# A change to a kernel

A Trainium2 kernel in raw Bass. Each change is traced through the code before it is run; then its result is given, and at the end why.

## The inputs

The reference program's inputs, by name, type and shape:

~~~text
x: float32 [2, 64, 96, 96]
L0_conv_n1_g: float32 [64]
L0_conv_n1_b: float32 [64]
L0_conv_w3: float32 [64, 1, 3, 3]
L0_conv_b3: float32 [64]
L0_conv_w5: float32 [64, 1, 5, 5]
L0_conv_b5: float32 [64]
L0_conv_w7: float32 [64, 1, 7, 7]
L0_conv_b7: float32 [64]
L0_conv_gate_w: float32 [64, 64]
L0_conv_gate_b: float32 [64]
L0_conv_proj_w: float32 [64, 64]
L0_conv_proj_b: float32 [64]
L0_conv_n2_g: float32 [64]
L0_conv_n2_b: float32 [64]
L0_conv_q_w: float32 [64, 64]
L0_conv_q_b: float32 [64]
L0_conv_k_w: float32 [64, 64]
L0_conv_k_b: float32 [64]
L0_conv_v_w: float32 [64, 64]
L0_conv_v_b: float32 [64]
~~~

## The kernel

This version passes the check below. Parts that the changes do not touch are left out, as marked.

~~~python
from contextlib import ExitStack
import numpy as np
import concourse.bass as bass
from concourse import mybir
F32 = mybir.dt.float32
F16 = mybir.dt.float16
ALU = mybir.AluOpType
ACT = mybir.ActivationFunctionType
AX = mybir.AxisListType
RMAX = bass.bass_isa.ReduceOp.max
B, C, H, W = 2, 64, 96, 96
P = 128
N = H * W
# ... lines 14 to 16 left out
CH = 512
HCH = CH // 2
NCH = NHALF // CH
NBLK = N // CH
NPAIR = N // (2 * P)
NQT = CH // P
NVIS = NQT * NCH
GP = 4
NG = NPAIR // GP
NSLOT = 12
H_ACT, H_DVE = 2, 3
KW = 7
PAD = KW // 2
# ... lines 30 to 34 left out
GROUPS, COLS = 4, 4
NK = C // GROUPS
NSET = NK // COLS
WN = WINDOWS * W
TAP_COLS = NK * KW
BAND_ROWS = 4
# ... lines 41 to 51 stand in the diff
ROUNDING = 1.0 + 2.0 ** -10
ONE = 2.0 ** 14
M_ROW = 1.0 / (ONE * 64)
def program(nc, x, x_rows, conv_w, per_row, per_channel, matrices, matrices_t, out):
    with ExitStack() as ctx:
        def sb(name, shape, dt=F32):
            return ctx.enter_context(nc.sbuf_tensor(name, shape, dt))
        def sem(name):
            return ctx.enter_context(nc.semaphore(name))
        def flat(t):
            return t.rearrange("p a b -> p (a b)")
        f_dram = nc.dram_tensor("f_scratch", (B, C, N), F32, kind="Internal").ap()
        ident = sb("ident", [P, P])
        ident16 = sb("ident16", [P, P], F16)
        ones = sb("ones", [P, P])
# ... lines 67 to 70 left out
        core = sb("core", [P, P])
# ... lines 72 to 79 left out
        N_XR, N_BANDS = B * NK * WINDOWS * XW, TAP_COLS * WROWS
        N_E, N_Q = NSLOT * 2 * CH, NHALF
        arena = sb("arena", [P, N_E + 2 * N_Q + NHALF])
        xr = arena[:, 0:N_XR].rearrange("p (b k w x) -> p b k w x", b=B, k=NK, w=WINDOWS)
        bands = arena[:, N_XR:N_XR + N_BANDS].rearrange("p (m r) -> p m r", r=WROWS)
        E = arena[:, 0:N_E].rearrange("p (t s c) -> p t s c", s=NSLOT, t=2)
# ... lines 86 to 90 left out
        N_QS = 2 * 3 * CH // 2
        QS = arena2[:, 0:N_QS].bitcast(F16).rearrange("p (s k c) -> p s k c", s=2, k=3)
        accA = arena2[:, N_QS:N_QS + 2 * CH].rearrange("p (s c) -> p s c", s=2)
        accB = arena2[:, N_QS + 2 * CH:N_QS + 3 * CH]
# ... lines 95 to 105 left out
        aff1 = sb("aff1", [P, B, 2, NK])
        aff = sb("aff", [P, 2])
        spread = sb("spread", [P, 2])
        reach = sb("reach", [P, 2])
        mean_abs = sb("mean_abs", [P, 1])
        grec = sb("grec", [P, 1])
# ... lines 112 to 127 stand in the diff
        V = vals[:].rearrange("p (t h c) -> p t h c", h=2, c=C)
        T = E[:, 0, 0:4, :]
        gs = E[:, 1, 0:4, :]
        QH, QL, KH, KL = QQ[:, 0, :], QQ[:, 1, :], KK[:, 0, :], KK[:, 1, :]
        ps = ctx.enter_context(nc.psum_tensor("ps", [P, 8, CH], F32))
        S_BANK, MX_BANK, ACC_BANK = 0, 4, 6
        SUM_BANK = MX_BANK
        GS_PAIRS = 4
        STAT_BANK = 3
# ... lines 137 to 141 left out
        xr_in = [[sem(f"xr_in{b}{q}") for q in range(NSET)] for b in range(B)]
# ... lines 143 to 164 left out
        norm_done = sem("norm_done")
# ... lines 166 to 173 left out
        proj_ready = sem("proj_ready")
        x1_ready = sem("x1_ready")
# ... lines 176 to 188 left out
        v_out = sem("v_out")
        mx_ready = sem("mx_ready")
        mx_free = sem("mx_free")
# ... lines 192 to 198 stand in the diff
        pv_free = sem("pv_free")
        adda_free = sem("adda_free")
        addb_free = sem("addb_free")
        accb_out = sem("accb_out")
        dumped = [sem("dumped0"), sem("dumped1")]
        sum_ready = sem("sum_ready")
# ... lines 205 to 214 stand in the diff
        QK_CHUNKS = [(0, 0)] + [(1, c) for c in range(NCH)] + [(0, c) for c in range(1, NCH)]
        ITEMS = QK_CHUNKS + [(2, g) for g in range(NCH)]
        LOOK = 3
        LATE = 2
        ITEM_BANK = (2, 3, 6)
# ... lines 220 to 226 left out
        def blk(b, j):
            return NBLK * b + j
        def slot_of(par, p):
            return (NPAIR * par + p) % NSLOT
        def is_seeded(b, p):
            return b in SEEDED and p % 2 == 1 and p >= 3
        SEEDS = sum(is_seeded(SEEDED[0], p) for p in range(NPAIR))
        def seeds_before(b, j, p):
# ... lines 235 to 242 stand in the diff
            def load_x(b):
                for h in (0, 1):
                    sp.dma_start(xs[C * h:C * h + C, :], x[b, :, h * NHALF:(h + 1) * NHALF]).then_inc(x_ready, 16)
            def load_rows(b):
                for q in range(NSET):
                    at = slice(COLS * q, COLS * q + COLS)
                    sp.dma_start(xr[:, b, at, :, :], x_rows[b, :, at, :, :]).then_inc(xr_in[b][q], 16)
# ... lines 250 to 257 left out
            def get_convolved(b, q):
                for half in (0, 1):
                    sp.dma_start(f[C * half + q:C * half + C:NSET, :], f_dram[b, q:C:NSET, half * NHALF:(half + 1) * NHALF]
# ... lines 261 to 269 left out
            for h in (0, 1):
                at = slice(C * h, C * h + C)
                sp.dma_start(wT[at, :, at], matrices_t[:, :, :]).then_inc(mat_in, 16)
                sp.dma_start(wnat[at, :, at], matrices[:, :, :]).then_inc(nat_in, 16)
# ... lines 274 to 304 left out
            def attend(b, i, par, store, queries=True, max_queries=True):
# ... lines 306 to 309 left out
                if queries:
                    if not (b == 0 and par == 0 and isinstance(i, int) and i == 0):
                        sp.wait_ge(s_ready, NPAIR * n)
# ... lines 313 to 316 left out
                if not (b == 0 and isinstance(i, int) and i == 0):
                    sp.wait_ge(o_ready, n)
                for h in (1, 0):
                    sp.dma_start(xst[C * h:C * h + C, par, :], x1[C * par:C * par + C, bass.ds(here + h * HCH, HCH)]
                                 ).then_inc(xst_ready[par], 16)
                if store:
                    store_out(b, i - 1, before, par)
            def store_out(b, i, at, par):
                sp.wait_ge(o_ready, blk(b, 2 * i + par) + 2)
# ... lines 326 to 328 left out
            for b in range(B):
# ... lines 330 to 347 left out
                store_out(b, NCH - 1, (NCH - 1) * CH, 0)
                store_out(b, NCH - 1, (NCH - 1) * CH, 1)
            for par in (0, 1):
                sp.wait_ge(o_stored[par], 32 * (B * NBLK // 2 + 1))
        @block.gpsimd
        def _(pool):
            band = shifts[0:K_ROWS, :, :]
            nc.gpsimd.memset(band, 0.0).then_inc(pool_step, 1)
            nc.gpsimd.memset(ident[:], 0.0).then_inc(pool_step, 1)
            nc.gpsimd.memset(ones[:], 1.0).then_inc(const_ready, 1)
            nc.gpsimd.memset(flat(wT[:]), 0.0).then_inc(const_ready, 1)
            nc.gpsimd.memset(flat(wnat), 0.0).then_inc(const_ready, 1)
# ... lines 360 to 370 left out
            nc.gpsimd.affine_select(out=ident[:], in_=ident[:], compare_op=ALU.not_equal, fill=1.0, base=0,
                                    pattern=[[-1, P]], channel_multiplier=1).then_inc(const_ready, 1)
            nc.gpsimd.memset(one16[:], ONE).then_inc(const_ready, 1)
            nc.gpsimd.sem_inc(adda_free, NSLOT)
# ... lines 375 to 377 left out
            for k in range(NSET):
                for e, w in enumerate((0, WINDOWS - 1)):
                    pool.wait_ge(rows_scaled, NK + COLS * (k + 1))
                    at = xr[:, 1, COLS * k:COLS * k + COLS, w, PAD:PAD + W]
                    nc.gpsimd.tensor_tensor(at, at, edges[:, e:e + 1].unsqueeze(2).to_broadcast([P, COLS, W]), ALU.mult
                                            ).then_inc(xr_ready, 1)
            def add_a(n, p):
                e = E[:, 0, slot_of(n % 2, p), :]
                pool.wait_ge(e_ready, NPAIR * n + p + 2)
                pool.wait_ge(adda_free, NSLOT + NPAIR * n + p)
# ... lines 388 to 432 stand in the diff
                    at = f[:, c * CH:(c + 1) * CH]
                    nc.gpsimd.tensor_tensor(at, at, gs[:, c % 3, :], ALU.mult).then_inc(fg_ready, 1)
                pool.wait_ge(spread_ready, b + 1)
                nc.gpsimd.partition_all_reduce(reach[:], spread[:], P, RMAX).then_inc(reach_ready, 1)
                for c, (which, chunk) in enumerate(QK_CHUNKS):
                    n = 2 * NCH * b + c
                    cols = slice(chunk * CH, (chunk + 1) * CH)
                    hi, lo = ((QH, QL), (KH, KL))[which]
                    pool.wait_ge(t_ready, n + 1)
                    pool.wait_ge(hi_ready, n + 1)
                    nc.gpsimd.tensor_tensor(lo[:, cols], T[:, c % 4, :], hi[:, cols], ALU.subtract).then_inc(lo_ready, 1)
# ... lines 444 to 450 stand in the diff
            def exponentials(n, p):
                m = NPAIR * n + p
                buf = p % 2
                act.wait_ge(s_ready, m + 1)
                act.wait_ge(pv_free, m + 1)
                act.wait_ge(adda_free, m + 1)
                if m >= NSLOT:
                    was, q = divmod(m - NSLOT, NPAIR)
                    b, j = divmod(was, NBLK)
                    if j < LASTS:
                        act.wait_ge(dumped[q // 2 % 2], dumps_before(b, j, q // 2) + 16)
                    else:
                        act.wait_ge(addb_free, NPAIR * b + q + 1)
                nc.scalar.activation(E[:, :, slot_of(n % 2, p), :],
                                     ps[:, S_BANK + 2 * buf:S_BANK + 2 * buf + 2, :],
                                     ACT.Exp, scale=bnd[:, 6:7]).then_inc(e_ready, 1)
# ... lines 467 to 483 stand in the diff
                    act.wait_ge(mb_ready, n)
                nc.scalar.activation(negm[:], m4[:].unsqueeze(2).to_broadcast([P, NQT, P]), ACT.Copy, scale=-M_ROW
                                     ).then_inc(nm_ready, 1)
            def place_maxima(n):
                act.wait_ge(mb_ready, n + 1)
# ... lines 489 to 498 stand in the diff
                    exponentials(n, p)
                    if p == ROW_SUMS + 3 and j:
                        copy_row_sums(n - 1, S_BANK)
                    if p + 2 < NPAIR and is_seeded(b, p + 2):
# ... lines 503 to 510 stand in the diff
                        place_maxima(n + 1)
            def root(n):
                act.wait_ge(var_ready, n + 1)
                nc.scalar.activation(var[:, 1:2], var[:, 0:1], ACT.Sqrt).then_inc(root_ready, 1)
            def scale_rows(b, k):
                at = xr[:, b, k, :, PAD:PAD + W]
                nc.scalar.activation(at, at, ACT.Identity, bias=aff1[:, b, 1, k:k + 1], scale=aff1[:, b, 0, k:k + 1]
                                     ).then_inc(rows_scaled, 1)
            def take_bands(i):
                act.wait_ge(bands_ps, i + 1)
                nc.scalar.activation(bands[:, :, BAND_ROWS * i:BAND_ROWS * i + BAND_ROWS].rearrange("p m r -> p r m"),
                                     ps[:, i, 0:BAND_ROWS * TAP_COLS].rearrange("p (r m) -> p r m", r=BAND_ROWS), ACT.Copy
# ... lines 523 to 525 left out
            for b in range(B):
# ... lines 527 to 530 left out
            for b in range(B):
                if b:
                    act.wait_ge(adda_free, NSLOT + pair0(b, 0) - GS_PAIRS)
                    act.wait_ge(addb_free, NPAIR * b - GS_PAIRS)
                for c in range(NCH):
                    n = NCH * b + c
                    act.wait_ge(gate_ready, n + 1)
                    if c >= 3:
                        act.wait_ge(fg_ready, n - 2)
                    nc.scalar.activation(gs[:, c % 3, :], ps[:, c % 2, :], ACT.Sigmoid,
# ... lines 541 to 549 stand in the diff
                    act.wait_ge(f_out[BESIDE % 2], 16 * COLS * (BESIDE // 2))
                    nc.scalar.activation(evac[:, BESIDE % 2, :, :], ps[:, 4:8, 0:WN], ACT.Copy).then_inc(conv_out, 1)
                act.wait_ge(x1_spread, b + 1)
                nc.scalar.activation(spread[:, 1:2], spread[:, 1:2], ACT.Sqrt).then_inc(spread_ready, 1)
                root(B + b)
                act.wait_ge(aff_ready, B + b + 1)
                for c in range(H_ACT):
                    nc.scalar.activation(f[:, c * CH:(c + 1) * CH], x1[:, c * CH:(c + 1) * CH], ACT.Identity, bias=aff[:, 1:2],
                                         scale=aff[:, 0:1]).then_inc(h_act, 1)
                act.wait_ge(scale_ready, b + 1)
                for i, (which, chunk) in enumerate(ITEMS):
                    bank = ITEM_BANK[i % 3]
                    if i == len(ITEMS) - 1:
                        widen_maxima(blk(b, 0))
                    if which == 2:
                        act.wait_ge(v_ps, NCH * b + chunk + 1)
                        nc.scalar.activation(vals[:, chunk * CH:(chunk + 1) * CH], ps[:, bank, :], ACT.Copy).then_inc(v_out, 1)
                    else:
# ... lines 568 to 572 left out
                        nc.scalar.activation((QH, KH)[which][:, chunk * CH:(chunk + 1) * CH], ps[:, bank, :], ACT.Identity,
                                             bias=plus, scale=by).then_inc(hi_ready, 1)
                        nc.scalar.activation(T[:, i % 4, :], ps[:, bank, :], ACT.Identity,
                                             bias=plus, scale=by).then_inc(t_ready, 1)
                place_maxima(blk(b, 0))
                for j in range(NBLK):
# ... lines 579 to 585 stand in the diff
            def chain(ins):
                steps[0] += 1
                ins.then_inc(dve_step, 1)
                dve.wait_ge(dve_step, steps[0])
            dve.sem_inc(o_ready, 1)
            dve.sem_inc(mx_free, 1)
            def row_masks():
                chain(nc.vector.tensor_reduce(fold[:], ident[:].rearrange("p (g i) -> p i g", g=GROUPS), AX.X, ALU.add))
                nc.vector.tensor_reduce(edges[:, 0:1], fold[:, 0:PAD], AX.X, ALU.add)
                nc.vector.tensor_reduce(edges[:, 1:2], fold[:, WROWS + PAD:WIN], AX.X, ALU.add)
                chain(nc.vector.tensor_reduce(edges[:, 2:3], fold[:, PAD:PAD + WROWS], AX.X, ALU.add))
                chain(nc.vector.tensor_scalar(edges[:, 0:2], edges[:, 0:2], -1.0, 1.0, ALU.mult, ALU.add))
                nc.vector.tensor_scalar(core[:], ones[:], edges[:, 2:3], None, ALU.mult).then_inc(core_ready, 1)
            def joint_kernel():
                dve.wait_ge(cw_in, 16)
                r = slice(0, K_ROWS)
                chain(nc.vector.tensor_tensor(wsum[r, :], wraw[r, 0, :], wraw[r, 1, :], ALU.add))
                nc.vector.tensor_tensor(wsum[r, :], wsum[r, :], wraw[r, 2, :], ALU.add).then_inc(wsum_ready, 1)
            def weight_norms():
                dve.wait_ge(nat_in, 32)
                dve.wait_ge(prm_in, 16)
                for k in (0, 1):
                    nc.vector.tensor_reduce(wstat[:, k:k + 1], wnat[:, k, :], AX.X, ALU.add,
# ... lines 609 to 614 left out
            def moments(n, share, gamma=None):
                bank = STAT1_BANK[n] if n < B else STAT_BANK
                dve.wait_ge(st_ps, 2 * n + 1)
                chain(nc.vector.tensor_scalar(tot[:], ps[:, bank, 0:2], share, None, ALU.mult))
                chain(nc.vector.tensor_tensor(dev[:, 0:1], mv[:, 0:1], tot[:, 0:1], ALU.subtract))
                nc.vector.tensor_tensor(dev[:, 1:2], dev[:, 0:1], dev[:, 0:1], ALU.mult).then_inc(st_in, 1)
                nc.vector.tensor_reduce(mean_abs[:], tot[:, 0:1], AX.X, ALU.max, apply_absolute_value=True)
                chain(nc.vector.tensor_scalar(tot[:, 0:1], tot[:, 0:1], -1.0, None, ALU.mult))
                dve.wait_ge(st_ps, 2 * n + 2)
                chain(nc.vector.scalar_tensor_tensor(out=tot[:, 1:2], in0=ps[:, bank, 2:3], scalar=share,
                                                     in1=tot[:, 1:2], op0=ALU.mult, op1=ALU.add))
                nc.vector.tensor_scalar(var[:, 0:1], tot[:, 1:2], EPS, None, ALU.add).then_inc(var_ready, 1)
                dve.wait_ge(root_ready, n + 1)
                chain(nc.vector.reciprocal(tot[:, 1:2], var[:, 1:2]))
# ... lines 629 to 636 left out
            def norm(n, gamma, beta):
                moments(n, 1.0 / P, gamma)
                nc.vector.scalar_tensor_tensor(out=aff[:, 1:2], in0=aff[:, 0:1], scalar=tot[:, 0:1], in1=prm[:, beta:beta + 1],
                                               op0=ALU.mult, op1=ALU.add).then_inc(aff_ready, 1)
            def row_stats(b):
# ... lines 642 to 646 left out
                nc.vector.bn_aggr(mv[:], flat(bn1[:])).then_inc(st_in, 1)
            def row_norm(b):
                dve.wait_ge(rowp_in, 16)
                moments(b, 1.0 / H)
                chain(nc.vector.tensor_scalar(aff1[:, b, 0, :], rowp[:, 0, :], tot[:, 1:2], None, ALU.mult))
                nc.vector.scalar_tensor_tensor(out=aff1[:, b, 1, :], in0=aff1[:, b, 0, :], scalar=tot[:, 0:1],
                                               in1=rowp[:, 1, :], op0=ALU.mult, op1=ALU.add).then_inc(aff_ready, 1)
            def mask_rows(k):
                dve.wait_ge(rows_scaled, COLS * (k + 1))
                for e, w in enumerate((0, WINDOWS - 1)):
                    at = xr[:, 0, COLS * k:COLS * k + COLS, w, PAD:PAD + W]
                    nc.vector.tensor_scalar(at, at, edges[:, e:e + 1], None, ALU.mult).then_inc(xr_ready, 1)
            def take_convolved(s):
# ... lines 660 to 662 left out
                nc.vector.tensor_copy(evac[:, s % 2, :, :], ps[:, conv_bank(s):conv_bank(s) + 4, 0:WN]).then_inc(conv_out, 1)
            def reduce_max(m, v, bank=MX_BANK):
# ... lines 665 to 667 left out
                nc.vector.reduce_max(flat(mxp[:])[:, v:v + 1], flat(ps[:, bank:bank + 2, :]), AX.X).then_inc(mx_free, 1)
# ... lines 669 to 673 left out
            def add_b(b, n, p):
                e = E[:, 1, slot_of(n % 2, p), :]
                dve.wait_ge(e_ready, NPAIR * n + p + 2)
                if p == 1:
                    nc.vector.tensor_tensor(ps[:, SUM_BANK, :], E[:, 1, slot_of(n % 2, 0), :], e, ALU.add).then_inc(addb_free, 2)
# ... lines 679 to 698 stand in the diff
                    dve.wait_ge(norm_done, n)
                at = slice(k * HCH // RECS, (k + 1) * HCH // RECS)
                nc.vector.reciprocal(rec[:, at], rsum[:, at]).then_inc(rec_ready, 1)
# ... lines 702 to 717 stand in the diff
                dve.wait_ge(norm_done, n + 1)
                dve.wait_ge(xst_ready[j % 2], done + 32)
                dve.wait_ge(o_stored[j % 2], done + 32)
                nc.vector.scalar_tensor_tensor(out=ot[:, j % 2, :], in0=pvt[:], scalar=prm[:, VB:VB + 1],
# ... lines 722 to 729 stand in the diff
                            if j:
                                reduce_max(NVIS * (n + 1) + AHEAD + p, AHEAD + p)
                            else:
                                v = p + p // 8
                                reduce_max(NVIS * (n + 1) + v, v)
# ... lines 735 to 760 stand in the diff
                mask_rows(k)
            row_stats(1)
            take_convolved(0)
            row_norm(1)
            nc.vector.tensor_copy(ident16[:], ident[:]).then_inc(const_ready, 1)
# ... lines 766 to 768 left out
            for b in range(B):
                def x1_stats(c):
                    dve.wait_ge(x1_ready, NCH * b + c + 1)
                    at = x1[:, c * CH:(c + 1) * CH]
                    nc.vector.bn_stats(bn[:, c, :], at).then_inc(bn_done, 1)
                for c in range(NCH):
                    n = NCH * b + c
# ... lines 776 to 781 stand in the diff
                                                   op1=ALU.add).then_inc(x1_ready, 1)
                    if c:
# ... lines 784 to 798 stand in the diff
                nc.vector.tensor_reduce(spread[:, 1:2], flat(bn[:])[:, 2:NCH * 6:3], AX.X, ALU.max).then_inc(x1_spread, 1)
                norm(B + b, G2, B2)
                def normalize_x1(first, last):
                    at = slice(first * CH, last * CH)
                    nc.vector.tensor_scalar(f[:, at], x1[:, at], aff[:, 0:1], aff[:, 1:2], ALU.mult, ALU.add).then_inc(h_dve, 1)
                dve.wait_ge(aff_ready, B + b + 1)
# ... lines 805 to 807 left out
                chain(nc.vector.scalar_tensor_tensor(out=bnd[:, 0:1], in0=reach[:, 0:1], scalar=mean_abs[:], in1=reach[:, 1:2],
                                                     op0=ALU.add, op1=ALU.add))
                chain(nc.vector.scalar_tensor_tensor(out=bnd[:, 0:1], in0=bnd[:, 0:1], scalar=tot[:, 1:2], in1=wmax[:, 4:5],
                                                     op0=ALU.mult, op1=ALU.mult))
                chain(nc.vector.tensor_tensor(bnd[:, 1:2], bnd[:, 0:1], wmax[:, 5:6], ALU.add))
                chain(nc.vector.scalar_tensor_tensor(out=bnd[:, 2:4], in0=wmax[:, 0:2], scalar=bnd[:, 1:2],
                                                     in1=wmax[:, 2:4], op0=ALU.mult, op1=ALU.add))
                chain(nc.vector.tensor_scalar(bnd[:, 2:4], bnd[:, 2:4], 1e-12, ROUNDING / QK_TOP, ALU.max, ALU.mult))
                chain(nc.vector.reciprocal(bnd[:, 4:6], bnd[:, 2:4]))
                nc.vector.tensor_tensor(bnd[:, 7:9], bnd[:, 4:6], prm[:, QB:QB + 2], ALU.mult).then_inc(scale_ready, 1)
                chain(nc.vector.tensor_tensor(bnd[:, 6:7], bnd[:, 2:3], bnd[:, 3:4], ALU.mult))
                chain(nc.vector.tensor_scalar(bnd[:, 6:7], bnd[:, 6:7], C ** -0.5, None, ALU.mult))
# ... lines 820 to 822 left out
                for c in range(NVIS):
                    kc, qt = divmod(c, NQT)
                    reduce_max(NVIS * blk(b, 0) + c, NCH * qt + kc, FIRST_MX[c % 2])
                maxima(blk(b, 0))
                for j in range(NBLK):
# ... lines 828 to 838 stand in the diff
            pe.sem_inc(pv_free, NSLOT)
            def stats(n, of, bank=STAT_BANK, between=None):
                pe.wait_ge(st_in, n + 1)
                nc.tensor.matmul(ps[:, bank, 0:2], of[:], mv[:], start=True, stop=True).then_inc(st_ps, 1)
# ... lines 843 to 845 left out
                nc.tensor.matmul(ps[:, bank, 2:3], of[:], dev[:, 1:2], start=True, stop=True).then_inc(st_ps, 1)
            def scores(par, p, peers, seeds=None):
                if peers is not None:
                    pe.wait_ge(e_ready, peers + 1)
                keys = slice(p * P, (p + 1) * P)
                terms = ((KH[:, keys], 0), (KL[:, keys], 0), (KH[:, keys], 1), (one16[:], 2))
                if seeds is not None:
                    pe.wait_ge(seeded, seeds)
                    terms = terms[:3]
                for k, (of, part) in enumerate(terms):
                    for t in (0, 1):
                        rows = slice(C * t, C * t + C)
                        for h in (0, 1):
                            cols = slice(C * h, C * h + C)
                            a = nc.tensor.matmul(ps[cols, S_BANK + 2 * (p % 2) + t, :], of[rows, cols], QS[rows, par, part, :],
# ... lines 861 to 863 left out
            def weigh(par, p, n):
                pe.wait_ge(e_ready, n + 2)
                for t in (0, 1):
                    for r in (0, 1):
                        rows = slice(C * r, C * r + C)
                        a = nc.tensor.matmul(ps[C * t:C * t + C, ACC_BANK + r, :], V[rows, p, t, :],
                                             E[rows, t, slot_of(par, p), :], start=(p == 0), stop=(p == NPAIR - 1),
                                             skip_group_check=True)
                a.then_inc(pv_free, 1)
            def max_scores(half, qt, kc, m, bank=MX_BANK):
                for t in (0, 1):
                    rows = slice(C * t, C * t + C)
                    for h in (0, 1):
                        a = nc.tensor.matmul(ps[C * h:C * h + C, bank + t, :], QM[rows, half, qt * P + C * h:qt * P + C * h + C],
                                             KH[rows, kc * CH:(kc + 1) * CH], start=True, stop=True)
                a.then_inc(mx_ready, 1)
            def spread_maxima(n):
                pe.wait_ge(nm_ready, n + 1)
                for q in range(NQT):
                    for h in (0, 1):
                        a = nc.tensor.matmul(ps[C * h:C * h + C, S_BANK, q * P:(q + 1) * P], negm[:, q, 0:C], ident16[:],
# ... lines 885 to 905 stand in the diff
                n0 = pair0(b, j)
                staged = (b * NCH + i + par + 1) * 64
                max_staged = (b * NCH + i + par + 1) * 32
                ahead_staged = (b * NCH + i + 2) * 32
                def visit(p):
                    if p < NPAIR - AHEAD:
# ... lines 912 to 915 left out
                    elif looks == 2:
                        v = p - (NPAIR - AHEAD)
                        pe.wait_ge(mx_free, NVIS * (n + 2) + v + 1)
                        max_scores(par, v // NCH, v % NCH, NVIS * (n + 2) + v)
                for p in range(0, NPAIR, 2):
                    if p == 0 and looks:
                        pe.wait_ge(qm_in[1 - par], max_staged)
                    if p == NPAIR - AHEAD and looks == 2:
                        pe.wait_ge(qm_in[par], ahead_staged)
                    visit(p)
                    if p + 2 < NPAIR:
                        if p == ROW_SUMS + 2 and not first:
                            pe.wait_ge(rs_copied, n)
                        scores(par, p + 2, n0 + p + 1)
                        scores(par, p + 3, n0 + p + 2, seeds_before(b, j, p + 4) if is_seeded(b, p + 3) else None)
                    elif looks:
                        pe.wait_ge(m_ready, n + 2)
# ... lines 933 to 936 left out
                    if p == 0 and not first:
                        pe.wait_ge(acc_free, n)
# ... lines 939 to 945 stand in the diff
                    if first and looks and p < NPAIR - AHEAD and p % 8 == 6:
                        v = p + 1 + p // 8 + 1
# ... lines 948 to 952 left out
            for i in range(BAND_GROUPS):
                for k in range(BAND_ROWS):
                    for g in range(GROUPS):
                        a = nc.tensor.matmul(ps[GRP * g:GRP * g + GRP, i, k * TAP_COLS:(k + 1) * TAP_COLS],
# ... lines 957 to 959 left out
            for bank in (BAND_GROUPS, BAND_GROUPS + 1):
                nc.tensor.matmul(ps[:, bank, 0:GROUPS * TAP_COLS], shifts[0:K_ROWS, 0:P // GRP, :].rearrange("p r i -> p (r i)"),
# ... lines 962 to 965 left out
            def convolve(b, q, taps=range(KW)):
# ... lines 967 to 971 left out
                for dx in taps:
                    for g in range(GROUPS):
                        rows = slice(GRP * g, GRP * g + GRP)
                        for h in range(COLS):
                            k = COLS * q + h
                            a = nc.tensor.matmul(
                                ps[GRP * h:GRP * h + WROWS, conv_bank(s) + g, 0:WN].rearrange("p (w x) -> p w x", x=W),
# ... lines 979 to 987 left out
            convolve(0, 2)
            convolve(0, 3)
# ... lines 990 to 995 stand in the diff
                if b:
                    pe.wait_ge(e_ready, pair0(b, 0) + 1)
                def gate(c):
# ... lines 999 to 1001 left out
                    nc.tensor.matmul(ps[:, c % 2, :], wT[:, WG, :], f[:, c * CH:(c + 1) * CH], start=True,
                                     stop=True).then_inc(gate_ready, 1)
# ... lines 1004 to 1015 stand in the diff
                    nc.tensor.matmul(ps[:, PROJ_BANK + c % 2, :], wT[:, WP, :], f[:, c * CH:(c + 1) * CH], start=True,
                                     stop=True).then_inc(proj_ready, 1)
                    if b == 0 and c < KW:
                        convolve(1, NSET - 2, (c,))
                if b == 0:
                    convolve(1, NSET - 1, range(0, 3))
                    stats(2 * (B + b), ones, between=lambda: convolve(1, NSET - 1, (3,)))
                    convolve(1, NSET - 1, range(4, KW))
                else:
                    stats(2 * (B + b), ones)
                def block0_maxima(c):
                    kc, qt = divmod(c, NQT)
                    if c == 0:
                        pe.wait_ge(qm_in[0], 32 * (NCH * b + 1))
                    if qt == 0:
                        pe.wait_ge(hi_ready, 2 * NCH * b + kc + 2)
# ... lines 1032 to 1038 stand in the diff
                    if i >= 3:
                        if ITEMS[i - 3][0] == 2:
                            pe.wait_ge(v_out, NCH * b + ITEMS[i - 3][1] + 1)
                        else:
                            pe.wait_ge(t_ready, 2 * NCH * b + i - 2)
                    bank = ITEM_BANK[i % 3]
                    if which == 2:
                        for q in range(NQT):
                            t = NQT * chunk + q
                            a = nc.tensor.matmul(ps[:, bank, q * P:(q + 1) * P], f[:, t * P:(t + 1) * P], wT[:, WV, :],
                                                 start=True, stop=True)
                        a.then_inc(v_ps, 1)
                    else:
# ... lines 1052 to 1055 left out
                        nc.tensor.matmul(ps[:, bank, :], wT[:, WQ + which, :], f[:, chunk * CH:(chunk + 1) * CH], start=True,
# ... lines 1057 to 1059 left out
                spread_maxima(blk(b, 0))
                pe.wait_ge(qs_in[0], 64 * (NCH * b + 1))
                pe.wait_ge(v_out, NCH * (b + 1))
                pe.wait_ge(m_ready, blk(b, 0) + 1)
# ... lines 1064 to 1073 left out
            row_sums_of_parts(B * NBLK - 1, MX_BANK + 1)
# ... lines 1075 to 1090 left out
        to = first - (WROWS * w - PAD)
# ... lines 1092 to 1114 left out
~~~

## The check

Each version is built for the chip and then run in the instruction-level simulator with its race detector on. The run must end, and the outputs must be finite and agree with the reference within bounds. A version can fail by a data race, a semaphore race, a deadlock, NaN or inf, wrong values, a read of memory that it has not written, or a refusal by the build. The simulator fills memory that was never written with NaN and refuses most reads of bytes that still belong to an earlier tile.

## Change 1, to the kernel above

~~~diff
--- before.py
+++ after.py
@@ -41,11 +41,11 @@
 BAND_GROUPS = WROWS // BAND_ROWS
 K_ROWS = KW + 1
 AHEAD = 4
-ROW_SUMS = 12
+ROW_SUMS = 18
 LASTS = NBLK - 1
-DUMP_AFTER = (8, 9, 11, 12, 14, 15, 17, 18, 20, 21, 23, 25, 27, 29, 31, 33, 35, 35)
-NDUMP = len(DUMP_AFTER)
-DUMPS_SUMMED = 6
+NDUMP = NPAIR // 2
+FOLD_AFTER = (5, 8, 11)
+NFOLD = len(FOLD_AFTER)
 RECS = 8
 SEEDED = (0, 1)
 QK_TOP = 2.0 ** 14
@@ -112,16 +112,16 @@
         bnd = sb("bnd", [P, 10])
         one16 = sb("one16", [P, P], F16)
         QM = sb("QM", [P, 2, CH], F16)
-        mseed = sb("mseed", [P, 2, CH])
         mxp = sb("mxp", [P, NQT, NCH])
         m4 = sb("m4", [P, NQT])
         negm = sb("negm", [P, NQT, P], F16)
         accS = sb("accS", [P, CH])
-        accD = sb("accD", [P, 2, 2 * CH])
+        accD = sb("accD", [P, 2, 2, 2 * CH])
         pvc = sb("pvc", [P, 2, HCH])
-        pvx = sb("pvx", [P, HCH])
         pvt = sb("pvt", [P, HCH])
-        rsum = sb("rsum", [P, HCH])
+        fin = sb("fin", [P, 2, HCH])
+        rsum, pvs = fin[:, 0, :], fin[:, 1, :]
+        twice = sb("twice", [P, C])
         rec = sb("rec", [P, HCH])
         xst = sb("xst", [P, 2, HCH])
         ot = sb("ot", [P, 2, HCH])
@@ -192,7 +192,6 @@
         nm_ready = sem("nm_ready")
         mb_ready = sem("mb_ready")
         m_ready = sem("m_ready")
-        mseed_ready = sem("mseed_ready")
         seeded = sem("seeded")
         s_ready = sem("s_ready")
         e_ready = sem("e_ready")
@@ -205,10 +204,10 @@
         rs_ready = sem("rs_ready")
         rs_copied = sem("rs_copied")
         rec_ready = sem("rec_ready")
-        pv_summed = sem("pv_summed")
+        folded = sem("folded")
         acc_copied = sem("acc_copied")
         acc_free = sem("acc_free")
-        pv_turned = sem("pv_turned")
+        twice_ready = sem("twice_ready")
         xst_ready = [sem("xst_ready0"), sem("xst_ready1")]
         o_ready = sem("o_ready")
         o_stored = [sem("o_stored0"), sem("o_stored1")]
@@ -235,8 +234,12 @@
             return SEEDS * (NBLK * SEEDED.index(b) + j) + sum(is_seeded(b, q) for q in range(p))
         def pair0(b, j):
             return NPAIR * blk(b, j)
+        def dumped_block(b, j):
+            return LASTS * b + j
         def dumps_before(b, j, g):
-            return 16 * (NDUMP // 2 * (LASTS * b + j) + g // 2)
+            return 16 * (NDUMP // 2 * dumped_block(b, j) + g // 2)
+        def folds_before(d, i):
+            return 16 * (NFOLD * d + i)
         block = ctx.enter_context(nc.Block())
         @block.sync
         def _(sp):
@@ -388,45 +391,57 @@
                 nc.gpsimd.tensor_tensor(accA[:, n % 2, :], accA[:, n % 2, :], e, ALU.add).then_inc(adda_free, 1)
             def first_a(n):
                 pool.wait_ge(e_ready, NPAIR * n + 3)
+                if n >= 2:
+                    pool.wait_ge(rs_ready, n - 1)
                 nc.gpsimd.tensor_tensor(accA[:, n % 2, :], E[:, 0, slot_of(n % 2, 0), :], E[:, 0, slot_of(n % 2, 1), :],
                                         ALU.add).then_inc(adda_free, 2)
             def dump(b, j, g):
-                n, k = blk(b, j), g % 2
+                n, k, d = blk(b, j), g % 2, dumped_block(b, j)
                 at = slot_of(n % 2, 2 * g)
                 pool.wait_ge(e_ready, NPAIR * n + 2 * g + 3)
                 if g >= 2:
                     pool.wait_ge(dumped[k], dumps_before(b, j, g))
-                    pool.dma_start(accD[:, k, :], E[:, 1, at:at + 2, :].rearrange("p s c -> p (s c)"), accum_op=ALU.add
+                    pool.dma_start(accD[:, d % 2, k, :], E[:, 1, at:at + 2, :].rearrange("p s c -> p (s c)"), accum_op=ALU.add
                                    ).then_inc(dumped[k], 16)
                 else:
-                    if n:
-                        pool.wait_ge(accb_out, n)
-                    pool.dma_start(accD[:, k, :], E[:, 1, at:at + 2, :].rearrange("p s c -> p (s c)")).then_inc(dumped[k], 16)
-            def total(n):
+                    if d:
+                        pool.wait_ge(dumped[k], dumps_before(b, j, g))
+                    if d >= 2:
+                        pool.wait_ge(folded, folds_before(d - 1, 0))
+                    pool.dma_start(accD[:, d % 2, k, :], E[:, 1, at:at + 2, :].rearrange("p s c -> p (s c)")
+                                   ).then_inc(dumped[k], 16)
+            def fold_dumps(b, j, i):
+                n, d = blk(b, j), dumped_block(b, j)
+                if i == 0:
+                    for k in (0, 1):
+                        pool.wait_ge(dumped[k], dumps_before(b, j + 1, 0))
+                    pool.dma_start(accD[:, d % 2, 0, :], accD[:, d % 2, 1, :], accum_op=ALU.add).then_inc(folded, 16)
+                else:
+                    pool.wait_ge(folded, folds_before(d, i))
+                    pool.wait_ge(adda_free, NSLOT + NPAIR * (n + 1))
+                    pool.dma_start(accA[:, n % 2, :], accD[:, d % 2, 0, (i - 1) * CH:i * CH], accum_op=ALU.add
+                                   ).then_inc(folded, 16)
+            def total(b):
+                n = blk(b, LASTS)
                 pool.wait_ge(adda_free, NSLOT + NPAIR * (n + 1))
-                pool.wait_ge(accb_out, n + 1)
-                if n:
-                    pool.wait_ge(rs_ready, n)
+                pool.wait_ge(accb_out, b + 1)
                 nc.gpsimd.tensor_tensor(accS[:], accA[:, n % 2, :], accB[:], ALU.add).then_inc(sum_ready, 1)
-            def fill_source(n):
-                pool.wait_ge(m_ready, n + 1)
-                nc.gpsimd.tensor_scalar(mseed[:, n % 2, :], QS[:, n % 2, 2, :], ONE * C, None, ALU.mult).then_inc(mseed_ready, 1)
+            def normalize(n):
+                pool.wait_ge(rec_ready, RECS * (n + 1))
+                pool.wait_ge(o_ready, n + 1)
+                nc.gpsimd.tensor_tensor(pvt[:], pvs, rec[:], ALU.mult).then_inc(norm_done, 1)
             def attend(b, j):
                 n = blk(b, j)
-                fill_source(n)
                 first_a(n)
-                for p in range(2, NPAIR):
-                    add_a(n, p)
-                    if j < LASTS:
-                        for g in range(NDUMP):
-                            if DUMP_AFTER[g] == p:
-                                dump(b, j, g)
-                    if j and p == DUMPS_SUMMED + 2:
-                        total(n - 1)
-                    if j and p == 33:
-                        pool.wait_ge(rec_ready, RECS * n)
-                        pool.wait_ge(pv_summed, 2 * n)
-                        nc.gpsimd.tensor_tensor(pvt[:], pvt[:], rec[:], ALU.mult).then_inc(norm_done, 1)
+                for p in range(1, NPAIR):
+                    if p > 1:
+                        add_a(n, p)
+                    if j < LASTS and p % 2:
+                        dump(b, j, p // 2)
+                    if j and p in FOLD_AFTER:
+                        fold_dumps(b, j - 1, FOLD_AFTER.index(p))
+                    if j and p == 31:
+                        normalize(n - 1)
             for b in range(B):
                 for c in range(NCH):
                     pool.wait_ge(sig_ready, NCH * b + c + 1)
@@ -444,7 +459,7 @@
                 for j in range(NBLK):
                     attend(b, j)
                 if b + 1 < B:
-                    total(blk(b, NBLK - 1))
+                    total(b)
         @block.scalar
         def _(act):
             act.sem_inc(e_ready, 1)
@@ -467,17 +482,14 @@
             def move_pv(n):
                 act.wait_ge(pv_free, NSLOT + NPAIR * (n + 1))
                 if n:
-                    act.wait_ge(pv_summed, 2 * n)
+                    act.wait_ge(rs_ready, n)
                 nc.scalar.activation(flat(pvc[:]), ps[:, ACC_BANK, :], ACT.Copy).then_inc(acc_copied, 1)
-            def turn_pv(n):
-                act.wait_ge(acc_free, n + 1)
-                for h in (0, 1):
-                    nc.scalar.activation(pvx[C * h:C * h + C, :], pvc[C - C * h:2 * C - C * h, h, :], ACT.Copy).then_inc(pv_turned, 1)
             def copy_row_sums(n, bank):
                 act.wait_ge(rs_ready, n + 1)
                 if n:
                     act.wait_ge(rec_ready, RECS * n)
-                nc.scalar.activation(rsum[:], ps[:, bank, 0:HCH], ACT.Copy).then_inc(rs_copied, 1)
+                    act.wait_ge(norm_done, n)
+                nc.scalar.activation(flat(fin[:]), ps[:, bank, :], ACT.Copy).then_inc(rs_copied, 1)
             def widen_maxima(n):
                 act.wait_ge(m4_done, n + 1)
                 if n:
@@ -489,10 +501,10 @@
                 nc.scalar.activation(QS[:, n % 2, 2, :], ps[:, S_BANK, :], ACT.Copy).then_inc(m_ready, 1)
             def seed(b, j, p):
                 n = blk(b, j)
-                act.wait_ge(mseed_ready, n + 1)
+                act.wait_ge(m_ready, n + 1)
                 act.wait_ge(e_ready, NPAIR * n + p)
-                nc.scalar.activation(ps[:, S_BANK + 2:S_BANK + 4, :], mseed[:, n % 2, :].unsqueeze(1).to_broadcast([P, 2, CH]), ACT.Copy
-                                     ).then_inc(seeded, 1)
+                nc.scalar.activation(ps[:, S_BANK + 2:S_BANK + 4, :], QS[:, n % 2, 2, :].unsqueeze(1).to_broadcast([P, 2, CH]), ACT.Copy,
+                                     scale=ONE * C).then_inc(seeded, 1)
             def attend(b, j):
                 n = blk(b, j)
                 for p in range(NPAIR):
@@ -503,8 +515,6 @@
                         seed(b, j, p + 2)
                     if p == 1 and j:
                         move_pv(n - 1)
-                    if p == 4 and j:
-                        turn_pv(n - 1)
                     if p == NPAIR - 3 and j + 1 < NBLK:
                         widen_maxima(n + 1)
                     if p == NPAIR - 1 and j + 1 < NBLK:
@@ -541,9 +551,7 @@
                                          bias=prm[:, GB:GB + 1]).then_inc(sig_ready, 1)
                     if b and c == 1:
                         move_pv(blk(b, 0) - 1)
-                    if b and c == 4:
-                        turn_pv(blk(b, 0) - 1)
-                    if b and c == 3:
+                    if b and c == 6:
                         copy_row_sums(blk(b, 0) - 1, MX_BANK + 1)
                 if b == 0:
                     act.wait_ge(conv_ps, BESIDE + 1)
@@ -579,7 +587,6 @@
                     attend(b, j)
                 if b + 1 == B:
                     move_pv(blk(b, NBLK - 1))
-                    turn_pv(blk(b, NBLK - 1))
         @block.vector
         def _(dve):
             steps = [0]
@@ -679,20 +686,12 @@
                 else:
                     dve.wait_ge(addb_free, NPAIR * b + p)
                     nc.vector.tensor_tensor(ps[:, SUM_BANK, :], ps[:, SUM_BANK, :], e, ALU.add).then_inc(addb_free, 1)
-            def sum_dumps(b, j):
-                n = blk(b, j)
-                for k in (0, 1):
-                    dve.wait_ge(dumped[k], dumps_before(b, j + 1, 0))
-                chain(nc.vector.tensor_tensor(accD[:, 0, :], accD[:, 0, :], accD[:, 1, :], ALU.add))
-                if n:
-                    dve.wait_ge(sum_ready, n)
-                nc.vector.tensor_tensor(accB[:], accD[:, 0, 0:CH], accD[:, 0, CH:2 * CH], ALU.add).then_inc(accb_out, 1)
-            def sums_out(b, n):
+            def sums_out(b):
                 dve.wait_ge(addb_free, NPAIR * (b + 1))
-                if n:
-                    dve.wait_ge(sum_ready, n)
+                if b:
+                    dve.wait_ge(sum_ready, b)
                 nc.vector.tensor_copy(accB[:], ps[:, SUM_BANK, :]).then_inc(accb_out, 1)
-                dve.wait_ge(accb_out, n + 1)
+                dve.wait_ge(accb_out, b + 1)
             def reciprocals(n, k):
                 dve.wait_ge(rs_copied, n + 1)
                 if n:
@@ -702,16 +701,10 @@
             def add_pv(n):
                 dve.wait_ge(acc_copied, n + 1)
                 nc.vector.tensor_tensor(flat(pvc[:]), ps[:, ACC_BANK + 1, :], flat(pvc[:]), ALU.add).then_inc(acc_free, 1)
-            def sum_pv(n):
-                dve.wait_ge(pv_turned, 2 * (n + 1))
-                dve.wait_ge(o_ready, n + 1)
-                for h in (0, 1):
-                    at = slice(C * h, C * h + C)
-                    nc.vector.tensor_tensor(pvt[at, :], pvc[at, h, :], pvx[at, :], ALU.add).then_inc(pv_summed, 1)
             def normalize(n):
                 dve.wait_ge(rec_ready, RECS * (n + 1))
-                dve.wait_ge(pv_summed, 2 * (n + 1))
-                nc.vector.tensor_tensor(pvt[:], pvt[:], rec[:], ALU.mult).then_inc(norm_done, 1)
+                dve.wait_ge(o_ready, n + 1)
+                nc.vector.tensor_tensor(pvt[:], pvs, rec[:], ALU.mult).then_inc(norm_done, 1)
             def write_out(b, j):
                 n = blk(b, j)
                 done = (b * (NBLK // 2) + j // 2) * 32
@@ -722,8 +715,6 @@
                                                in1=xst[:, j % 2, :], op0=ALU.add, op1=ALU.add).then_inc(o_ready, 1)
             def attend(b, j):
                 n = blk(b, j)
-                if j:
-                    add_pv(n - 1)
                 for p in range(NPAIR):
                     if p < NPAIR - AHEAD:
                         if j + 1 < NBLK:
@@ -735,26 +726,25 @@
                     elif j + 2 < NBLK:
                         v = p - (NPAIR - AHEAD)
                         reduce_max(NVIS * (n + 2) + v, v)
+                    if j and p == 0:
+                        add_pv(n - 1)
                     if j == LASTS and p + 1 < NPAIR:
                         add_b(b, n, p + 1)
-                    if j and p == 10:
-                        sum_pv(n - 1)
-                    if j and p == DUMPS_SUMMED:
-                        sum_dumps(b, j - 1)
                     if j == 0 and p < NPAIR - AHEAD and p % 8 == 7:
                         reduce_max(NVIS * (n + 1) + p + p // 8 + 1, p + p // 8 + 1)
                     if p == NPAIR - AHEAD - 1 and j + 1 < NBLK:
                         maxima(n + 1)
                     if j:
-                        if ROW_SUMS + 5 <= p < ROW_SUMS + 5 + 2 * RECS and p % 2:
-                            reciprocals(n - 1, (p - ROW_SUMS - 5) // 2)
+                        if ROW_SUMS + 5 <= p < ROW_SUMS + 5 + RECS:
+                            reciprocals(n - 1, p - ROW_SUMS - 5)
                         if p == 35:
                             write_out(b, j - 1)
                 if j == LASTS:
-                    sums_out(b, n)
+                    sums_out(b)
             joint_kernel()
             dve.wait_ge(const_ready, 4)
             row_masks()
+            nc.vector.tensor_tensor(twice[:], ident[:, 0:C], ident[:, C:P], ALU.add).then_inc(twice_ready, 1)
             row_stats(0)
             row_norm(0)
             for k in range(NSET):
@@ -776,6 +766,8 @@
                     dve.wait_ge(proj_ready, n + 1)
                     if c == 0:
                         dve.wait_ge(x_ready, 32 * (b + 1))
+                    if b and c == NCH - 1:
+                        dve.wait_ge(xst_ready[LASTS % 2], 32 * (NBLK // 2) * b)
                     at = x1[:, c * CH:(c + 1) * CH]
                     nc.vector.scalar_tensor_tensor(out=at, in0=ps[:, PROJ_BANK + c % 2, :], scalar=prm[:, PB:PB + 1],
                                                    in1=xs[:, c * CH:(c + 1) * CH], op0=ALU.add,
@@ -784,15 +776,14 @@
                         x1_stats(c - 1)
                     if b and c == 2:
                         add_pv(blk(b, 0) - 1)
-                    if b and c in (4, 5):
-                        for k in range(RECS // 2 * (c - 4), RECS // 2 * (c - 3)):
+                    if b and c in (6, 7):
+                        for k in range(RECS // 2 * (c - 6), RECS // 2 * (c - 5)):
                             reciprocals(blk(b, 0) - 1, k)
-                    if b and c == 6:
-                        sum_pv(blk(b, 0) - 1)
+                    if b and c == 8:
                         normalize(blk(b, 0) - 1)
-                    if b and c == 7:
-                        write_out(b - 1, NBLK - 1)
                 x1_stats(NCH - 1)
+                if b:
+                    write_out(b - 1, NBLK - 1)
                 dve.wait_ge(bn_done, NCH * (b + 1))
                 nc.vector.bn_aggr(mv[:], flat(bn[:])).then_inc(st_in, 1)
                 nc.vector.tensor_reduce(spread[:, 0:1], flat(bn[:])[:, 1:NCH * 6:3], AX.X, ALU.max, apply_absolute_value=True)
@@ -828,11 +819,12 @@
                     attend(b, j)
             n = blk(B - 1, NBLK - 1)
             add_pv(n)
-            sum_pv(n)
             dve.wait_ge(rs_ready, n + 1)
             dve.wait_ge(norm_done, n)
             nc.vector.reciprocal(rec[:], ps[:, MX_BANK + 1, 0:HCH]).then_inc(rec_ready, RECS)
-            normalize(n)
+            dve.wait_ge(rec_ready, RECS * (n + 1))
+            dve.wait_ge(o_ready, n + 1)
+            nc.vector.tensor_tensor(pvt[:], ps[:, MX_BANK + 1, HCH:CH], rec[:], ALU.mult).then_inc(norm_done, 1)
             write_out(B - 1, NBLK - 1)
         @block.tensor
         def _(pe):
@@ -885,21 +877,32 @@
                                              start=True, stop=True)
                 a.then_inc(mb_ready, 1)
             def row_sums_of_parts(n, bank):
-                pe.wait_ge(accb_out, n + 1)
+                pe.wait_ge(accb_out, B)
                 for h in (0, 1):
                     nc.tensor.matmul(ps[C * h:C * h + C, bank, 0:HCH], ones[:, 0:C],
                                      accB[:, h * HCH:(h + 1) * HCH], start=True, stop=False)
                 pe.wait_ge(adda_free, NSLOT + NPAIR * (n + 1))
                 for h in (0, 1):
-                    a = nc.tensor.matmul(ps[C * h:C * h + C, bank, 0:HCH], ones[:, 0:C],
-                                         accA[:, n % 2, h * HCH:(h + 1) * HCH], start=False, stop=True)
+                    nc.tensor.matmul(ps[C * h:C * h + C, bank, 0:HCH], ones[:, 0:C],
+                                     accA[:, n % 2, h * HCH:(h + 1) * HCH], start=False, stop=True)
+                value_sums(n, bank)
+            def value_sums(n, bank):
+                pe.wait_ge(acc_free, n + 1)
+                for h in (0, 1):
+                    a = nc.tensor.matmul(ps[C * h:C * h + C, bank, HCH:CH], twice[:], pvc[:, h, :], start=True, stop=True)
                 a.then_inc(rs_ready, 1)
-            def row_sums(n, bank):
-                pe.wait_ge(sum_ready, n + 1)
+            def row_sums(b, j, bank):
+                n = blk(b, j)
+                if j < LASTS:
+                    pe.wait_ge(folded, folds_before(dumped_block(b, j) + 1, 0))
+                    sums = accA[:, n % 2, :]
+                else:
+                    pe.wait_ge(sum_ready, b + 1)
+                    sums = accS[:]
                 for h in (0, 1):
-                    a = nc.tensor.matmul(ps[C * h:C * h + C, bank, 0:HCH], ones[:, 0:C],
-                                         accS[:, h * HCH:(h + 1) * HCH], start=True, stop=True)
-                a.then_inc(rs_ready, 1)
+                    nc.tensor.matmul(ps[C * h:C * h + C, bank, 0:HCH], ones[:, 0:C],
+                                     sums[:, h * HCH:(h + 1) * HCH], start=True, stop=True)
+                value_sums(n, bank)
             def attend(b, i, par, first=False, looks=2):
                 j = 2 * i + par
                 n = blk(b, j)
@@ -939,7 +942,7 @@
                     weigh(par, p, n0 + p)
                     if p == ROW_SUMS and not first:
                         pe.wait_ge(e_ready, n0 + p + 4)
-                        row_sums(n - 1, S_BANK)
+                        row_sums(b, j - 1, S_BANK)
                     if p == NPAIR - 4 and looks:
                         pe.wait_ge(e_ready, n0 + p + 4)
                         spread_maxima(n + 1)
@@ -990,6 +993,7 @@
             convolve(1, 0)
             convolve(1, 1)
             pe.wait_ge(conv_out, BESIDE)
+            pe.wait_ge(twice_ready, 1)
             pe.wait_ge(mat_in, 32)
             pe.wait_ge(const_ready, 6)
             for b in range(B):
@@ -1004,12 +1008,12 @@
                 pe.wait_ge(f_in, 16 * 2 * NSET * (b + 1))
                 gate(0)
                 gate(1)
-                if b:
-                    row_sums(blk(b, 0) - 1, MX_BANK + 1)
                 for c in range(NCH):
                     n = NCH * b + c
                     if c + 2 < NCH:
                         gate(c + 2)
+                    if b and c == 4:
+                        row_sums(b - 1, LASTS, MX_BANK + 1)
                     pe.wait_ge(fg_ready, n + 1)
                     if c >= 2:
                         pe.wait_ge(x1_ready, n - 1)
@@ -1032,7 +1036,8 @@
                     if c >= 2:
                         pe.wait_ge(mx_free, NVIS * blk(b, 0) + c)
                     max_scores(0, qt, kc, NVIS * blk(b, 0) + c, FIRST_MX[c % 2])
-                pe.wait_ge(o_ready, NBLK * b + 1)
+                if b:
+                    pe.wait_ge(rs_copied, NBLK * b)
                 for i, (which, chunk) in enumerate(ITEMS):
                     if i == 2 and b == 0:
                         pe.wait_ge(conv_out, 2 * NSET)
~~~

### Trace

1. Hunks in order.
 - Constants: ROW_SUMS 12 to 18; DUMP_AFTER replaced by NDUMP = 18; FOLD_AFTER = (5, 8, 11).
 - Tensors: mseed, pvx and rsum go; accD gains a parity; fin (rsum, pvs) and twice arrive.
 - Semaphores: mseed_ready, pv_summed and pv_turned go; folded and twice_ready arrive.
 - Helpers: dumped_block, folds_before.
 - Pool: first_a waits on rs_ready; dump has parity; fold_dumps, total(b) and normalize are new or changed; fill_source goes.
 - ACT: move_pv, copy_row_sums into fin, seed from QS; turn_pv goes; batch-boundary copy at c == 6.
 - DVE: sum_dumps and sum_pv go; sums_out(b), normalize, add_pv at p == 0, reciprocals at p 23 to 30, twice, xst wait at c == 8, write_out after x1_stats, new final block.
 - PE: value_sums, row_sums(b, j, bank), twice_ready wait, row_sums at c == 4, o_ready wait replaced by rs_copied.

2. Counts: NHALF 4608, NCH 9, NBLK 18, NPAIR 36, LASTS 17. Dumps g = 0..17 fall at p = 1, 3, ..., 35, nine per parity k, matching dumps_before = 16*(9d + g//2). dumped_block gives d = 0..16 for batch 0 and 17..33 for batch 1, with no gap.

3. Can `dumped[k]` be met by the wrong increments? dump g = 0 of d = 1 waits 16*9 = 144, so all earlier k = 0 DMAs have landed. g = 4 waits 16*(9d+2), covering g = 0 and 2. Each DMA on k waits for its predecessor. By the Trainium skill's DMA page two in-flight DMAs sharing a semaphore are the danger; here at most one per semaphore is in flight. ACT's `dumps_before(...) + 16` for slot reuse therefore names exactly one DMA.

4. Does `folded` have the same property? Within d, i = 1 waits 16*(3d+1) and i = 2 waits 16*(3d+2). But i = 0 waits only on dumped. For block n' its d-1 folds belong to block n'-2; `first_a` of n' waited `rs_ready >= n'-1`, raised after row_sums(n'-2), which waited folded 48*d. So Pool is transitively behind them. Batch boundary: d = 17 folds in n' = 19, first_a waited rs_ready 18, past block 17 and so past d = 16.

5. Is accD overwritten early? dump g < 2 of d >= 2 waits `folds_before(d - 1, 0)` = 48(d-1): all folds of d-2, the same parity, are done. At d = 2 that is 48, fold set 0. The accumulating pair g >= 2 waits its own predecessor, so the read-modify-write hazard does not arise.

6. accA: the fold adds into accA[n%2] while Pool adds to the other parity in block n+1. The PE reads after 48*(d+1). first_a(n+2) waits rs_ready n+1, after that read. total(0) reads accA[1] of block 17 after adda_free 12+36*18 and accb_out 1; row_sums for LASTS waits sum_ready 1. No overlap found.

7. Value math: twice[i, c] is 1 where i mod 64 = c, so `twice` by pvc[:, h, :] gives pvc[c, h] + pvc[64+c, h] on rows 64h + c. That is what sum_pv with pvx made. All operands are F32, K = 128, output 64 by 256. DVE writes twice after const_ready 4 and row_masks; PE waits twice_ready 1.

8. Does start=True in value_sums destroy the row sums in columns 0:256 of the same bank? The Trainium skill's PSUM page says the flag clears bits, not data, over the bank and quadrants. In row_sums_of_parts the start=False matmuls precede value_sums, so no open group loses its bits.

9. Bank 0 at p = 18: PE waits e_ready n0+22, which with the initial 1 means exp 20 has read banks 0 and 1. scores(22) at loop p = 20 waits `rs_copied, n`; ACT copies at p = 21, after exp 21 on banks 2 and 3. Seeds touch only banks 2 and 3. Consistent with ROW_SUMS+2 and +3.

10. pvc and fin: move_pv(n) waits rs_ready n, the value_sums of n-1. add_pv raises acc_free, which value_sums waits. copy_row_sums(n) waits rec_ready 8n and norm_done n, so neither half of fin is still wanted. Pool's normalize has only SBUF operands; its o_ready n+1 means write_out(n-1) has read pvt.

11. Cycle at mid-block? PE visit(0), then DVE reduce_max(0), then add_pv waits ACT at p = 1, which needs the previous block's weigh. PE's acc_free wait comes after visit(0). DVE p = 23 waits ACT p = 21, which needs PE p = 18, which needs folds at Pool p = 11. Pool p = 31 waits DVE p = 30; ACT can run to pair 42 meanwhile. No edge goes back.

12. Batch boundary b = 1. PE at c = 4 has issued gate(6), proj(3); it waits sum_ready 1 and acc_free 18 from DVE c == 2, which needs proj 2 and ACT's move_pv at c == 1. ACT copies at c == 6; DVE reciprocals at 6 and 7 cover k = 0..7; normalize at c == 8 waits o_ready 18, given in block 17. No circle.

13. x1 chunk 8 is now rewritten before write_out of block 17. Does the xst load still read it? DVE waits xst_ready[1] >= 288, and write_out(17) needs 8*32+32 = 288, the same load. Parity 0 was waited by write_out(16). Closed.

14. PE's o_ready wait is gone. Bank 5 is covered by rs_copied 18; bank 4 by accb_out through sum_ready; banks 6 and 7 by acc_free.

15. The seed: QS is fp16 and scale is 2^14*64 into fp32 PSUM, the product mseed held. m_ready n+1 covers the ACT write.

16. Final block: DVE adds pv, PE waits accb_out 2, adda_free and acc_free 36; DVE then reads bank 5 as one PSUM input per op. Counts rec_ready 288 and norm_done 36 fit.

17. Does `if j < LASTS` and `accA[:, n % 2, :]` in PE's row_sums meet a runtime i? SP's attend tests isinstance(i, int); PE's calls stand in left-out lines (1064 to 1073), so this stays an open risk. Net SBUF growth is 4352 bytes per partition; the total cannot be formed.

18. Forecast: no fault appears in the printed lines. The riskiest new access is the DMA fold into accA, closed by `pe.wait_ge(folded, folds_before(dumped_block(b, j) + 1, 0))` and first_a's rs_ready wait. A pass is expected, with a build refusal the main remaining doubt.

Verdict before the run: it passes the check (chance of passing: 70 in 100).

### Result

The version passed the check. It also gave the right result on a Trainium2 chip.

## Why change 1 passed

A near version failed with a data race:

~~~text
RaceCondition: Single-core race (core 0)
WRITE(arena) without proper synchronization with prior op READ(arena) that updates xst_ready1 to 272, but this WRITE only waited on xst_ready1 >= 256. The prior op is SDMA packets on HWDGE queue of SP (qSPDynamicHW) engines 0,1,2,3,4,5,6,7,8,9,10,11,12,13,14,15 (#239 on engine 0).
Prior Instruction I-314 :  SP DMACopy wait:S[o_ready]>=17 out=[dt.float32@xst_set+33024:[[512, 64], [1, 256]]] in=[dt.float32@arena_set+1697024:[[26112, 64], [1, 256]]] queue=qSPDynamicHW mode=Copy oob_is_err=True cce_op=AluOpType.bypass single_packet=False ant_dge_precooked=False  update:S[xst_ready1]+=16
[cut]
~~~

From that version to this one:

~~~diff
--- before.py
+++ after.py
@@ -767,4 +767,6 @@
                     if c == 0:
                         dve.wait_ge(x_ready, 32 * (b + 1))
+                    if b and c == NCH - 1:
+                        dve.wait_ge(xst_ready[LASTS % 2], 32 * (NBLK // 2) * b)
                     at = x1[:, c * CH:(c + 1) * CH]
                     nc.vector.scalar_tensor_tensor(out=at, in0=ps[:, PROJ_BANK + c % 2, :], scalar=prm[:, PB:PB + 1],
~~~

It holds because one wait orders the last rewrite of `x1` behind the SP load that still reads it. The place that broke is the batch boundary: `write_out(b - 1, NBLK - 1)` moved from `c == 7` to after `x1_stats(NCH - 1)`. Its own wait, `dve.wait_ge(xst_ready[j % 2], done + 32)`, is 8*32 + 32 = 288 for block 17, and in the old order it came before the `c == 8` write to `x1`.

In the near version that write goes first. The last DVE wait on that semaphore is then block 15's, 7*32 + 32 = 256, which is the message's `xst_ready1 >= 256`. The prior READ is `I-314`, waiting `o_ready>=17`, the first issued of block 17's two loads, which brings `xst_ready1` to 272. Its source offset, 1697024 = 64*26112 + 25856, is the last 256 columns of the arena row, the second half of chunk 8 if `x1` is the arena's last part. The printed part of the message does not name the writing instruction; it is likely the `scalar_tensor_tensor` at `c == NCH - 1`.

`dve.wait_ge(xst_ready[LASTS % 2], 32 * (NBLK // 2) * b)` gives 32*9 = 288, both halves. Parity 0 was already waited for by block 16's `write_out`. The rule comes from the message and from the Trainium skill's DMA page: only the full count shows that a DMA is done.

The trace in hindsight. The forecast was right, and step 13 decided it: it found the chunk 8 rewrite and gave 288, the wait that the near version lacks.

Step 11 is false in "ACT can run to pair 42 meanwhile". When Pool reaches `normalize` at p = 31, `first_a` and `add_a` have raised `adda_free` to 12 + 36n + 32 = 36n + 44, so `act.wait_ge(adda_free, m + 1)` admits pair 43. Other waits may stop ACT sooner; no cycle follows.

Step 18 called the fold into `accA` the riskiest access, but the near run failed at step 13's place.

Step 17 rested on left-out calls; the pass settles that the build accepts `j < LASTS` and `accA[:, n % 2, :]`, and that the SBUF total fits.

To carry over. When a consumer that waits on a DMA's semaphore is moved later, check whether that same wait also ordered a rewrite of the DMA's source, and compare the count still waited for with the full count of the last load.
